# A change to a kernel

A Trainium2 kernel in Tile. Each change is traced through the code before it is run; then its result is given, and at the end why.

## The inputs

From the reference program:

~~~python
kernel_name = 'mk_macaron_d1_jaxref_r8_32f7de'
~~~

The reference program's inputs, by name, type and shape:

~~~text
L0_attn_x: float32 [8, 512, 128]
L0_attn_q_w: float32 [128, 128]
L0_attn_q_b: float32 [128]
L0_attn_kv_w: float32 [128, 256]
L0_attn_kv_b: float32 [256]
L0_attn_o_w: float32 [128, 128]
L0_attn_o_b: float32 [128]
L0_ffn_ln_gamma: float32 [128]
L0_ffn_ln_beta: float32 [128]
L0_ffn_abel_w: float32 [128, 128]
L0_ffn_abel_b: float32 [128]
L0_ffn_moe_gate_w: float32 [128, 8]
L0_ffn_moe_gate_b: float32 [8]
L0_ffn_ew1: float32 [8, 128, 256]
L0_ffn_eb1: float32 [8, 256]
L0_ffn_ew2: float32 [8, 256, 128]
L0_ffn_eb2: float32 [8, 128]
L0_ffn_gens: float32 [3, 128, 128]
L0_ffn_gc_w: float32 [256, 1]
L0_ffn_gc_b: float32 [1]
~~~

## The kernel

This version passes the check below.

~~~python
from contextlib import ExitStack
import concourse.bass as bass
import concourse.tile as tile
from concourse import mybir
from concourse.masks import make_identity
from concourse._compat import with_exitstack
F32 = mybir.dt.float32
AF = mybir.ActivationFunctionType
ALU = mybir.AluOpType
AX = mybir.AxisListType
PSUM = bass.MemoryType.PSUM
DRAM = bass.MemoryType.DRAM
P = 128
NB, S = 8, 512
TT = S // P
NH, HD = 16, 8
NG, GH = 4, 4
NE = 8
NHH = 2
NROT = 3
EPS = 1e-5
NEG = -1.0e30
SQUARINGS = 20
TAYLOR = 8
R_KEY, R_QUERY, R_MAX, R_ALL = 8, 9, 10, 32
C_GAMMA, C_BETA, C_ABEL, C_GCA, C_GCM = 0, 1, 2, 3, 4
C_QB, C_KB, C_EB1, N_COLS = 5, 9, 13, 29
W_GATE, W_VB, W_OB, W_GCB, N_ROWS = 0, 8, 136, 264, 265
@with_exitstack
def tile_macaron(
    ctx: ExitStack,
    tc: tile.TileContext,
    x: bass.AP,
    qk_w: bass.AP,
    v_w: bass.AP,
    o_w: bass.AP,
    cols: bass.AP,
    rows: bass.AP,
    gate_w: bass.AP,
    abel_w: bass.AP,
    ew1: bass.AP,
    ew2: bass.AP,
    eb2: bass.AP,
    gens: bass.AP,
    alibi_q: bass.AP,
    alibi_k: bass.AP,
    rank: bass.AP,
    out: bass.AP,
):
    nc = tc.nc
    V, A, G, T = nc.vector, nc.scalar, nc.gpsimd, nc.tensor
    const = ctx.enter_context(tc.tile_pool(name="const", bufs=1))
    stat = ctx.enter_context(tc.tile_pool(name="stat", bufs=2))
    xs = [const.tile([P, TT, P], F32, name=f"x{b}", tag=f"x{b}") for b in range(NB)]
    def load_x(b):
        nc.sync.dma_start(out=xs[b], in_=x[b].rearrange("(t p) d -> p t d", p=P))
    def load(shape, src, name):
        t = const.tile(shape, F32, name=name, tag=name)
        nc.sync.dma_start(out=t, in_=src)
        return t
    load_x(0)
    load_x(1)
    cs = load([P, N_COLS], cols, "cs")
    rw = load([P, N_ROWS], rows.partition_broadcast(P), "rw")
    rk = load([P, NE], rank.partition_broadcast(P), "rk")
    gw = load([P, NE], gate_w, "gw")
    aw = load([P, P], abel_w, "aw")
    e2b = load([NE, P], eb2, "e2b")
    gn = load([P, NROT, P], gens.rearrange("n p d -> p n d"), "gn")
    w1 = load([P, NE, NHH * P], ew1.rearrange("e d h -> d e h"), "w1")
    w2 = load([P, NE * NHH, P], ew2.rearrange("e (c p) d -> p (e c) d", p=P), "w2")
    for b in range(2, NB):
        load_x(b)
    qkw = load([P, 2, NG, P], qk_w, "qkw")
    vw = load([P, P], v_w, "vw")
    ow = load([P, P], o_w, "ow")
    aq = load([P, S], alibi_q, "aq")
    ak = load([P, NG, S], alibi_k, "ak")
    ident = const.tile([P, P], F32, name="ident", tag="ident")
    make_identity(nc, ident)
    eps_c = const.tile([P, 1], F32, name="eps_c", tag="eps_c")
    G.memset(eps_c, EPS)
    eye2 = const.tile([P, 2, P], F32, name="eye2", tag="eye2")
    for i in range(2):
        G.tensor_copy(eye2[:, i, :], ident)
    mask_q = const.tile([P, S], F32, name="mask_q", tag="mask_q")
    G.memset(mask_q, 0.0)
    G.affine_select(
        out=mask_q[:, S - P :], in_=mask_q[:, S - P :], pattern=[[-1, P]],
        compare_op=ALU.is_ge, fill=NEG, base=0, channel_multiplier=1,
    )
    mask_k = const.tile([P, 2, P], F32, name="mask_k", tag="mask_k")
    G.memset(mask_k, 0.0)
    for i in range(2):
        G.affine_select(
            out=mask_k[:, i, :], in_=mask_k[:, i, :], pattern=[[1, P]],
            compare_op=ALU.is_ge, fill=NEG, base=0, channel_multiplier=-1,
        )
    gc_b = const.tile([P, 2, P], F32, name="gc_b", tag="gc_b")
    G.memset(gc_b, 1.0)
    for i, c in enumerate((C_GCA, C_GCM)):
        G.tensor_scalar(
            gc_b[:, i, :], gc_b[:, i, :], cs[:, c : c + 1], None, ALU.mult
        )
    half_gcb = const.tile([P, 1], F32, name="half_gcb", tag="half_gcb")
    V.tensor_scalar(half_gcb, rw[:, W_GCB : W_GCB + 1], 0.5, None, ALU.mult)
    rot = const.tile([P, P], F32, name="rot", tag="rot")
    def layer_norm(src, dst, name):
        n = len(src)
        st = stat.tile([P, n * TT, 6], F32, name=f"st{name}", tag=f"st{n}")
        mv = stat.tile([P, n * TT, 2], F32, name=f"mv{name}", tag=f"mv{n}")
        rs = stat.tile([P, n * TT], F32, name=f"rs{name}", tag=f"rs{n}")
        for i in range(n):
            for t in range(TT):
                V.bn_stats(st[:, i * TT + t, :], src[i][:, t, :])
        for t in range(n * TT):
            V.bn_aggr(mv[:, t, :], st[:, t, :])
        A.activation(rs, mv[:, :, 1], AF.Sqrt, bias=eps_c)
        V.reciprocal(rs, rs)
        for i in range(n):
            for t in range(TT):
                j = i * TT + t
                V.tensor_scalar(
                    dst[i][:, t, :], src[i][:, t, :], mv[:, j, 0:1], rs[:, j : j + 1],
                    ALU.subtract, ALU.mult,
                )
    def rotation_steps(work, psum):
        b = [work.tile([P, 2, P], F32, name=f"rb{i}", tag=f"rb{i}", bufs=1) for i in range(NROT)]
        cur = [None] * NROT
        for i in range(NROT):
            V.tensor_scalar(b[i][:, 0, :], gn[:, i, :], 0.5**SQUARINGS, None, ALU.mult)
            pt = psum.tile([P, 2, P], F32, name=f"rt{i}", tag="misc")
            T.transpose(pt[:, 0, :], b[i][:, 0, :], ident)
            V.tensor_copy(b[i][:, 1, :], pt[:, 0, :])
            cur[i] = work.tile([P, 2, P], F32, name=f"rc{i}", tag=f"rc{i}")
            V.scalar_tensor_tensor(
                cur[i], b[i], 1.0 / TAYLOR, eye2, ALU.mult, ALU.add
            )
        yield
        def product(left, right, name):
            pp = psum.tile([P, 2, P], F32, name=name, tag="misc")
            for j in range(2):
                T.matmul(pp[:, j, :], left[:, 1 - j, :], right[:, j, :], start=True, stop=True)
            return pp
        for k in range(TAYLOR - 1, -SQUARINGS, -1):
            for i in range(NROT):
                old = cur[i]
                new = work.tile([P, 2, P], F32, name=f"rc{i}_{k}", tag=f"rc{i}")
                if k > 0:
                    pp = product(b[i], old, f"rp{i}_{k}")
                else:
                    pp = product(old, old, f"rp{i}_{k}")
                if k > 1:
                    V.scalar_tensor_tensor(new, pp, 1.0 / k, eye2, ALU.mult, ALU.add)
                elif k == 1:
                    V.tensor_copy(new, pp)
                else:
                    V.scalar_tensor_tensor(new, old, 2.0, pp, ALU.mult, ALU.add)
                cur[i] = new
            yield
        full = []
        for i in range(NROT):
            f = work.tile([P, 2, P], F32, name=f"rf{i}", tag=f"rc{i}")
            V.tensor_add(f, cur[i], eye2)
            full.append(f)
        acc = full[NROT - 1][:, 0, :]
        for i in range(NROT - 2, -1, -1):
            pp = psum.tile([P, P], F32, name=f"rr{i}", tag="misc")
            T.matmul(pp, full[i][:, 1, :], acc, start=True, stop=True)
            acc = rot if i == 0 else work.tile([P, P], F32, name=f"ra{i}", tag=f"ra{i}", bufs=1)
            V.tensor_copy(acc, pp)
            yield
    def feed_forward(n, last):
        with ExitStack() as ph:
            keep = ph.enter_context(tc.tile_pool(name=f"f{n}keep", bufs=4))
            two = ph.enter_context(tc.tile_pool(name=f"f{n}two", bufs=2))
            hid = ph.enter_context(tc.tile_pool(name=f"f{n}hid", bufs=5))
            route = ph.enter_context(tc.tile_pool(name=f"f{n}route", bufs=2))
            dram = ph.enter_context(tc.tile_pool(name=f"f{n}dram", bufs=4, space=DRAM))
            ps_h = ph.enter_context(tc.tile_pool(name=f"f{n}psh", bufs=3, space=PSUM))
            ps_m = ph.enter_context(tc.tile_pool(name=f"f{n}psm", bufs=2, space=PSUM))
            ps_x = ph.enter_context(tc.tile_pool(name=f"f{n}psx", bufs=3, space=PSUM))
            made = {}
            def prepare(p):
                bs = (2 * p, 2 * p + 1)
                nt = 2 * TT
                x1 = [keep.tile([P, TT, P], F32, name=f"x1_{n}_{b}", tag="x1") for b in bs]
                xh = [two.tile([P, TT, P], F32, name=f"xh_{n}_{b}", tag="xh") for b in bs]
                layer_norm([xs[b] for b in bs], x1, f"a{n}_{p}")
                layer_norm(x1, xh, f"b{n}_{p}")
                xT = []
                pl = ps_x.tile([P, nt, NE], F32, name=f"pl{n}_{p}", tag="misc")
                for i, b in enumerate(bs):
                    pt = ps_x.tile([P, TT, P], F32, name=f"pt{n}_{b}", tag="misc")
                    for t in range(TT):
                        T.transpose(pt[:, t, :], xh[i][:, t, :], ident)
                    xt = keep.tile([P, S], F32, name=f"xT{n}_{b}", tag="xT")
                    V.tensor_scalar(
                        xt, pt.rearrange("p t q -> p (t q)"),
                        cs[:, C_GAMMA : C_GAMMA + 1], cs[:, C_BETA : C_BETA + 1],
                        ALU.mult, ALU.add,
                    )
                    xT.append(xt)
                for i in range(2):
                    for t in range(TT):
                        T.matmul(
                            pl[:, i * TT + t, :], xT[i][:, t * P : (t + 1) * P], gw,
                            start=True, stop=True,
                        )
                def r3(name):
                    return route.tile([P, nt, NE], F32, name=f"{name}{n}_{p}", tag=name)
                def r2(name):
                    return route.tile([P, nt], F32, name=f"{name}{n}_{p}", tag=name)
                def wide(ap):
                    return ap.unsqueeze(2).to_broadcast([P, nt, NE])
                rank_b = rk.unsqueeze(1).to_broadcast([P, nt, NE])
                lg = r3("lg")
                V.tensor_tensor(
                    lg, pl, rw[:, W_GATE : W_GATE + NE].unsqueeze(1).to_broadcast([P, nt, NE]),
                    ALU.add,
                )
                def pick(lg, k):
                    top, hot, first = r2(f"top{k}"), r3(f"hot{k}"), r2(f"first{k}")
                    V.tensor_reduce(top, lg, AX.X, ALU.max)
                    V.tensor_tensor(hot, lg, wide(top), ALU.is_equal)
                    V.tensor_tensor(hot, hot, rank_b, ALU.mult)
                    V.tensor_reduce(first, hot, AX.X, ALU.max)
                    V.tensor_tensor(hot, hot, wide(first), ALU.is_equal)
                    return top, hot
                top1, hot1 = pick(lg, 1)
                rest = r3("rest")
                V.scalar_tensor_tensor(rest, hot1, -3.0e38, lg, ALU.mult, ALU.add)
                top2, hot2 = pick(rest, 2)
                wa, wb = r2("wa"), r2("wb")
                V.tensor_sub(wb, top2, top1)
                A.activation(wb, wb, AF.Exp)
                V.tensor_scalar_add(wa, wb, 1.0)
                V.reciprocal(wa, wa)
                V.tensor_mul(wb, wb, wa)
                V.tensor_tensor(hot1, hot1, wide(wa), ALU.mult)
                V.tensor_tensor(hot2, hot2, wide(wb), ALU.mult)
                V.tensor_add(hot1, hot1, hot2)
                for i, b in enumerate(bs):
                    pw = ps_x.tile([NE, S], F32, name=f"pw{n}_{b}", tag="misc")
                    for t in range(TT):
                        T.transpose(pw[:, t * P : (t + 1) * P], hot1[:, i * TT + t, :], ident)
                    wT = keep.tile([NE, S], F32, name=f"wT{n}_{b}", tag="wT")
                    V.tensor_copy(wT, pw)
                    wd = dram.tile([NE, S], F32, name=f"wd{n}_{b}", tag="wd")
                    nc.sync.dma_start(out=wd, in_=wT)
                    wB = two.tile([P, NE, S], F32, name=f"wB{n}_{b}", tag="wB")
                    nc.sync.dma_start(out=wB, in_=wd.partition_broadcast(P))
                    made[b] = (x1[i], xT[i], wT, wB)
            def experts(b, between):
                x1, xT, wT, wB = made[b]
                macc = ps_m.tile([P, S], F32, name=f"macc{n}_{b}", tag="macc")
                abT = two.tile([P, S], F32, name=f"abT{n}_{b}", tag="abT")
                ahead = []
                def add(e, c, hs):
                    i = e * NHH + c
                    T.matmul(macc, w2[:, i, :], hs, start=(i == 0), stop=False)
                for s in range(NE * NHH + 1):
                    e, c = divmod(s - 1, NHH)
                    hp = ps_h.tile([P, S], F32, name=f"hp{n}_{b}_{s}", tag="hp")
                    if s == 0:
                        T.matmul(hp, aw, xT, start=True, stop=True)
                        A.activation(abT, hp, AF.Gelu, bias=cs[:, C_ABEL : C_ABEL + 1])
                        continue
                    T.matmul(hp, w1[:, e, c * P : (c + 1) * P], xT, start=True, stop=True)
                    hs = hid.tile([P, S], F32, name=f"hs{n}_{b}_{s}", tag="hs")
                    k = C_EB1 + s - 1
                    A.activation(hs, hp, AF.Gelu, bias=cs[:, k : k + 1])
                    V.tensor_mul(hs, hs, wB[:, e, :])
                    ahead.append((e, c, hs))
                    if len(ahead) > 3:
                        add(*ahead.pop(0))
                    between(s)
                for a in ahead:
                    add(*a)
                T.matmul(macc, e2b, wT, start=False, stop=True)
                mo = two.tile([P, S], F32, name=f"mo{n}_{b}", tag="mo")
                A.copy(mo, macc)
                return abT, mo
            def finish(b, abT, mo):
                x1 = made[b][0]
                pm = ps_x.tile([P, S], F32, name=f"pm{n}_{b}", tag="misc")
                T.matmul(pm, rot, mo, start=True, stop=True)
                moT = two.tile([P, S], F32, name=f"moT{n}_{b}", tag="moT")
                A.copy(moT, pm)
                pz = ps_x.tile([P, S], F32, name=f"pz{n}_{b}", tag="misc")
                T.matmul(pz, gc_b[:, 0, :], abT, start=True, stop=False)
                T.matmul(pz, gc_b[:, 1, :], moT, start=False, stop=True)
                gt = two.tile([P, S], F32, name=f"gt{n}_{b}", tag="gt")
                A.activation(gt, pz, AF.Tanh, bias=half_gcb, scale=0.5)
                G.tensor_sub(moT, moT, abT)
                V.scalar_tensor_tensor(gt, gt, 1.0, moT, ALU.add, ALU.mult)
                V.scalar_tensor_tensor(gt, gt, 0.5, abT, ALU.mult, ALU.add)
                po = ps_x.tile([P, TT, P], F32, name=f"po{n}_{b}", tag="misc")
                for t in range(TT):
                    T.transpose(po[:, t, :], gt[:, t * P : (t + 1) * P], ident)
                V.tensor_add(x1, x1, po)
                V.scalar_tensor_tensor(xs[b], x1, 0.5, xs[b], ALU.mult, ALU.add)
                if last:
                    nc.sync.dma_start(
                        out=out[b].rearrange("(t p) d -> p t d", p=P), in_=xs[b]
                    )
            prepare(0)
            steps = rotation_steps(two, ps_x) if n == 0 else iter(())
            waiting = None
            for b in range(NB):
                def between(s):
                    nonlocal waiting
                    if b == 0:
                        next(steps, None)
                        next(steps, None)
                    elif s == 4 and waiting is not None:
                        finish(*waiting)
                        waiting = None
                    if s == 6 and b % 2 == 0 and b + 2 < NB:
                        prepare(b // 2 + 1)
                waiting = (b, *experts(b, between))
                for _ in steps:
                    pass
            finish(*waiting)
    def attention():
        with ExitStack() as ph:
            once = ph.enter_context(tc.tile_pool(name="aonce", bufs=1))
            two = ph.enter_context(tc.tile_pool(name="atwo", bufs=2))
            prob = ph.enter_context(tc.tile_pool(name="aprob", bufs=12))
            ps_s = ph.enter_context(tc.tile_pool(name="apss", bufs=2, space=PSUM))
            ps_y = ph.enter_context(tc.tile_pool(name="apsy", bufs=2, space=PSUM))
            ps_x = ph.enter_context(tc.tile_pool(name="apsx", bufs=2, space=PSUM))
            scale = HD**-0.5
            V.tensor_scalar(qkw[:, 0, :, :], qkw[:, 0, :, :], scale, None, ALU.mult)
            V.tensor_scalar(
                cs[:, C_QB : C_QB + NG], cs[:, C_QB : C_QB + NG], scale, None, ALU.mult
            )
            vas = [once.tile([P, TT, NH, 32], F32, name=f"va{i}", tag=f"va{i}") for i in range(2)]
            mxs = [once.tile([P, TT, P], F32, name=f"mx{i}", tag=f"mx{i}") for i in range(2)]
            for t in vas:
                G.memset(t, 0.0)
                G.memset(t[:, :, :, HD : HD + 1], 1.0)
            for t in mxs:
                G.memset(t, 0.0)
            junk = once.tile([P, S], F32, name="junk", tag="junk")
            hTs = {}
            def prepare(p):
                bs = (2 * p, 2 * p + 1)
                xh = [two.tile([P, TT, P], F32, name=f"ah{b}", tag="ah") for b in bs]
                layer_norm([xs[b] for b in bs], xh, f"c{p}")
                for i, b in enumerate(bs):
                    pt = ps_x.tile([P, TT, P], F32, name=f"apt{b}", tag="misc")
                    for t in range(TT):
                        T.transpose(pt[:, t, :], xh[i][:, t, :], ident)
                    hT = two.tile([P, S], F32, name=f"hT{b}", tag="hT", bufs=4)
                    A.copy(hT, pt.rearrange("p t q -> p (t q)"))
                    hTs[b] = hT
                    G.tensor_tensor(
                        xs[b], xs[b],
                        rw[:, W_OB : W_OB + P].unsqueeze(1).to_broadcast([P, TT, P]), ALU.add,
                    )
            def strips(b, g, side, name):
                pp = ps_x.tile([P, S], F32, name=f"{name}p{b}_{g}", tag="misc")
                T.matmul(pp, qkw[:, side, g, :], hTs[b], start=True, stop=True)
                t = two.tile([P, S], F32, name=f"{name}{b}_{g}", tag=name)
                c = (C_QB, C_KB)[side] + g
                V.scalar_tensor_tensor(
                    t, pp, cs[:, c : c + 1], aq if side == 0 else ak[:, g, :], ALU.add, ALU.add
                )
                return t
            def values(b):
                va = vas[b % 2]
                pv = ps_x.tile([P, TT, P], F32, name=f"pv{b}", tag="misc")
                for t in range(TT):
                    T.matmul(
                        pv[:, t, :], hTs[b][:, t * P : (t + 1) * P], vw, start=True, stop=True
                    )
                for t in range(TT):
                    V.tensor_tensor(
                        va[:, t, :, 0:HD],
                        pv[:, t, :].rearrange("p (h d) -> p h d", d=HD),
                        rw[:, W_VB : W_VB + P].rearrange("p (h d) -> p h d", d=HD),
                        ALU.add,
                    )
                return va
            def scores(name):
                return [
                    ps_s.tile([P, 2, S], F32, name=f"{name}{j}", tag="sc") for j in range(2)
                ]
            def maxima(b, g):
                qT = strips(b, g, 0, "qT")
                kT = strips(b, g, 1, "kT")
                mx = mxs[g % 2]
                for i in range(TT):
                    n = (i + 1) * P
                    sc = scores(f"sa{b}_{g}_{i}_")
                    for j in range(GH):
                        r = slice(32 * j, 32 * j + R_ALL)
                        T.matmul(
                            sc[j // 2][:, j % 2, :n], qT[r, i * P : n], kT[r, :n],
                            start=True, stop=True,
                        )
                    for j in range(GH):
                        c = 32 * j + R_MAX
                        V.tensor_tensor_reduce(
                            junk[:, :n], sc[j // 2][:, j % 2, :n], mask_q[:, S - n :],
                            1.0, -3.0e38, ALU.add, ALU.max, mx[:, i, c : c + 1],
                        )
                pt = ps_x.tile([P, TT, P], F32, name=f"pm{b}_{g}", tag="misc")
                for i in range(TT):
                    T.transpose(pt[:, i, :], mx[:, i, :], ident)
                qm = two.tile([P, S], F32, name=f"qm{b}_{g}", tag="qm")
                V.tensor_sub(qm, qT, pt.rearrange("p t q -> p (t q)"))
                return kT, qm
            def weighted(b, g, va, kT, qm, ys):
                py = ps_y.tile([P, S], F32, name=f"py{b}_{g}", tag="py")
                for kt in range(TT):
                    q0 = kt * P
                    n = S - q0
                    sc = scores(f"sb{b}_{g}_{kt}_")
                    for j in range(GH):
                        r = slice(32 * j, 32 * j + R_ALL)
                        T.matmul(
                            sc[j // 2][:, j % 2, :n], kT[r, q0 : q0 + P], qm[r, q0:],
                            start=True, stop=True,
                        )
                    pr = []
                    for i in range(2):
                        V.tensor_tensor(sc[i][:, :, :P], sc[i][:, :, :P], mask_k, ALU.add)
                        t = prob.tile([P, 2, S], F32, name=f"pr{b}_{g}_{kt}_{i}", tag="pr")
                        A.activation(t[:, :, :n], sc[i][:, :, :n], AF.Exp)
                        pr.append(t)
                    for j in range(GH):
                        T.matmul(
                            py[32 * j : 32 * j + 32, q0:], va[:, kt, g * GH + j, :],
                            pr[j // 2][:, j % 2, :n], start=(kt == 0), stop=(kt == TT - 1),
                        )
                yT = two.tile([P, S], F32, name=f"yT{b}_{g}", tag="yT")
                A.copy(yT, py)
                pt = ps_x.tile([P, TT, GH, 32], F32, name=f"pyt{b}_{g}", tag="misc")
                for t in range(TT):
                    T.transpose(
                        pt[:, t, :, :].rearrange("p j r -> p (j r)"),
                        yT[:, t * P : (t + 1) * P], ident,
                    )
                rc = two.tile([P, TT, GH], F32, name=f"rc{b}_{g}", tag="rc")
                V.reciprocal(rc, pt[:, :, :, HD])
                V.tensor_tensor(
                    ys[:, :, g * GH : (g + 1) * GH, :], pt[:, :, :, 0:HD],
                    rc.unsqueeze(3).to_broadcast([P, TT, GH, HD]), ALU.mult,
                )
            def project(b, ys):
                pt = ps_x.tile([P, TT, P], F32, name=f"pyT{b}", tag="misc")
                for t in range(TT):
                    T.transpose(pt[:, t, :], ys[:, t, :, :].rearrange("p h d -> p (h d)"), ident)
                yT = two.tile([P, TT, P], F32, name=f"yo{b}", tag="yo")
                A.copy(yT, pt)
                po = ps_x.tile([P, TT, P], F32, name=f"apo{b}", tag="misc")
                for t in range(TT):
                    T.matmul(po[:, t, :], yT[:, t, :], ow, start=True, stop=True)
                V.tensor_add(xs[b], xs[b], po)
            prepare(0)
            pending = None
            for b in range(NB):
                va = values(b)
                ys = two.tile([P, TT, NH, HD], F32, name=f"ys{b}", tag="ys")
                for g in range(NG):
                    kq = maxima(b, g)
                    if pending is not None:
                        pending()
                    if g == 1 and b % 2 == 0 and b + 2 < NB:
                        prepare(b // 2 + 1)
                    def pending(b=b, g=g, va=va, kq=kq, ys=ys):
                        weighted(b, g, va, *kq, ys)
                        if g == NG - 1:
                            project(b, ys)
            pending()
    feed_forward(0, False)
    attention()
    feed_forward(1, True)
def kernel(**inputs):
    import numpy as _np
    import concourse.bacc as _bacc
    import concourse.tile as _tile
    from concourse import mybir as _mybir
    from concourse.bass_utils import run_bass_kernel_spmd as _run
    i = {k.removeprefix("L0_"): _np.asarray(v) for k, v in inputs.items()}
    f32 = _np.float32
    qk_w = _np.zeros((P, 2, NG, GH, 32), f32)
    qk_w[:, 0, :, :, :HD] = i["attn_q_w"].reshape(P, NG, GH, HD)
    qk_w[:, 1, :, :, :HD] = i["attn_kv_w"][:, :P].reshape(P, NG, GH, HD)
    qk_b = _np.zeros((GH, 32, 2, NG), f32)
    qk_b[:, :HD, 0] = i["attn_q_b"].reshape(NG, GH, HD).transpose(1, 2, 0)
    qk_b[:, :HD, 1] = i["attn_kv_b"][:P].reshape(NG, GH, HD).transpose(1, 2, 0)
    cols = _np.concatenate(
        [
            i["ffn_ln_gamma"][:, None],
            i["ffn_ln_beta"][:, None],
            i["ffn_abel_b"][:, None],
            i["ffn_gc_w"][:P],
            i["ffn_gc_w"][P:],
            qk_b.reshape(P, 2 * NG),
            i["ffn_eb1"].reshape(NE * NHH, P).T,
        ],
        axis=1,
    )
    rows = _np.concatenate(
        [i["ffn_moe_gate_b"], i["attn_kv_b"][P:], i["attn_o_b"], i["ffn_gc_b"]]
    )
    at = _np.arange(S, dtype=f32)
    slope = _np.arange(1, NH + 1, dtype=f32).reshape(NG, GH).T / f32(NH)
    alibi_q = _np.zeros((GH, 32, S), f32)
    alibi_q[:, R_KEY] = 1.0
    alibi_q[:, R_QUERY] = at
    alibi_k = _np.zeros((GH, 32, NG, S), f32)
    alibi_k[:, R_KEY] = slope[:, :, None] * at
    alibi_k[:, R_QUERY] = -slope[:, :, None]
    alibi_k[:, R_MAX] = 1.0
    rank = _np.arange(NE, 0, -1, dtype=f32)
    given = {
        "x": i["attn_x"],
        "qk_w": qk_w.reshape(P, 2, NG, P),
        "v_w": i["attn_kv_w"][:, P:],
        "o_w": i["attn_o_w"],
        "cols": cols,
        "rows": rows,
        "gate_w": i["ffn_moe_gate_w"],
        "abel_w": i["ffn_abel_w"],
        "ew1": i["ffn_ew1"],
        "ew2": i["ffn_ew2"],
        "eb2": i["ffn_eb2"],
        "gens": i["ffn_gens"],
        "alibi_q": alibi_q.reshape(P, S),
        "alibi_k": alibi_k.reshape(P, NG, S),
        "rank": rank,
    }
    nc = _bacc.Bacc("TRN2", target_bir_lowering=False, num_devices=1)
    arrays, args = {}, []
    for name, a in given.items():
        a = _np.ascontiguousarray(a)
        arrays[f"in_{name}_dram"] = a
        args.append(
            nc.dram_tensor(
                f"in_{name}_dram", a.shape, _mybir.dt.from_np(a.dtype), kind="ExternalInput"
            ).ap()
        )
    args.append(
        nc.dram_tensor("out_0_dram", (NB, S, P), _mybir.dt.float32, kind="ExternalOutput").ap()
    )
    with _tile.TileContext(nc) as tc:
        tile_macaron(tc, *args)
    r = _run(nc, [arrays], core_ids=[0])
    return r.results[0]["out_0_dram"]
~~~

## The check

Each version is built for the chip and then run in the instruction-level simulator with its race detector on. The run must end, and the outputs must be finite and agree with the reference within bounds. A version can fail by a data race, a semaphore race, a deadlock, NaN or inf, wrong values, a read of memory that it has not written, or a refusal by the build. The simulator fills memory that was never written with NaN and refuses most reads of bytes that still belong to an earlier tile. Tile gives a tile its slot at its first write; tiles of one tag take their slots in the order in which the code first writes them, while other ready work may be reordered; a deadlock over slots is found when the kernel is built.

## Change 1, to the kernel above

~~~diff
--- before.py
+++ after.py
@@ -5,6 +5,7 @@
 from concourse.masks import make_identity
 from concourse._compat import with_exitstack
 F32 = mybir.dt.float32
+BF16 = mybir.dt.bfloat16
 AF = mybir.ActivationFunctionType
 ALU = mybir.AluOpType
 AX = mybir.AxisListType
@@ -83,19 +84,20 @@
     eye2 = const.tile([P, 2, P], F32, name="eye2", tag="eye2")
     for i in range(2):
         G.tensor_copy(eye2[:, i, :], ident)
-    mask_q = const.tile([P, S], F32, name="mask_q", tag="mask_q")
+    mask_q = const.tile([P, P], BF16, name="mask_q", tag="mask_q")
     G.memset(mask_q, 0.0)
     G.affine_select(
-        out=mask_q[:, S - P :], in_=mask_q[:, S - P :], pattern=[[-1, P]],
+        out=mask_q, in_=mask_q, pattern=[[-1, P]],
         compare_op=ALU.is_ge, fill=NEG, base=0, channel_multiplier=1,
     )
-    mask_k = const.tile([P, 2, P], F32, name="mask_k", tag="mask_k")
+    mask_k = const.tile([P, P], BF16, name="mask_k", tag="mask_k")
     G.memset(mask_k, 0.0)
-    for i in range(2):
-        G.affine_select(
-            out=mask_k[:, i, :], in_=mask_k[:, i, :], pattern=[[1, P]],
-            compare_op=ALU.is_ge, fill=NEG, base=0, channel_multiplier=-1,
-        )
+    G.affine_select(
+        out=mask_k, in_=mask_k, pattern=[[1, P]],
+        compare_op=ALU.is_ge, fill=NEG, base=0, channel_multiplier=-1,
+    )
+    ident_h = const.tile([P, P], BF16, name="ident_h", tag="ident_h")
+    G.tensor_copy(ident_h, ident)
     gc_b = const.tile([P, 2, P], F32, name="gc_b", tag="gc_b")
     G.memset(gc_b, 1.0)
     for i, c in enumerate((C_GCA, C_GCM)):
@@ -342,7 +344,6 @@
                 G.memset(t[:, :, :, HD : HD + 1], 1.0)
             for t in mxs:
                 G.memset(t, 0.0)
-            junk = once.tile([P, S], F32, name="junk", tag="junk")
             hTs = {}
             def prepare(p):
                 bs = (2 * p, 2 * p + 1)
@@ -401,10 +402,14 @@
                             start=True, stop=True,
                         )
                     for j in range(GH):
-                        c = 32 * j + R_MAX
-                        V.tensor_tensor_reduce(
-                            junk[:, :n], sc[j // 2][:, j % 2, :n], mask_q[:, S - n :],
-                            1.0, -3.0e38, ALU.add, ALU.max, mx[:, i, c : c + 1],
+                        T.matmul(
+                            sc[j // 2][:, j % 2, i * P : n], ident_h, mask_q,
+                            start=False, stop=True, skip_group_check=True,
+                        )
+                    cols = mx[:, i, :].rearrange("p (j r) -> p j r", r=32)
+                    for h in range(2):
+                        V.tensor_reduce(
+                            cols[:, 2 * h : 2 * h + 2, R_MAX], sc[h][:, :, :n], AX.X, ALU.max
                         )
                 pt = ps_x.tile([P, TT, P], F32, name=f"pm{b}_{g}", tag="misc")
                 for i in range(TT):
@@ -424,9 +429,13 @@
                             sc[j // 2][:, j % 2, :n], kT[r, q0 : q0 + P], qm[r, q0:],
                             start=True, stop=True,
                         )
+                    for j in range(GH):
+                        T.matmul(
+                            sc[j // 2][:, j % 2, :P], ident_h, mask_k,
+                            start=False, stop=True, skip_group_check=True,
+                        )
                     pr = []
                     for i in range(2):
-                        V.tensor_tensor(sc[i][:, :, :P], sc[i][:, :, :P], mask_k, ALU.add)
                         t = prob.tile([P, 2, S], F32, name=f"pr{b}_{g}_{kt}_{i}", tag="pr")
                         A.activation(t[:, :, :n], sc[i][:, :, :n], AF.Exp)
                         pr.append(t)
~~~

### Trace

**Step 1. Inventory of the hunks.**
- `BF16` is a new module name.
- `mask_q` becomes `[P, P]` bf16 in the const pool, with its triangle over the whole tile.
- `mask_k` becomes `[P, P]` bf16, with one triangle and no pair dimension.
- `ident_h` is a new `[P, P]` bf16 const tile, copied from `ident` on the Pool queue.
- `junk` (`[P, S]` fp32, pool `aonce`) goes.
- In `maxima`, four `tensor_tensor_reduce` become four accumulating matmuls into the `sc` banks, plus two `tensor_reduce` into `mx` through a local name `cols`.
- In `weighted`, two Vector adds on `sc` become four accumulating matmuls.

**Step 2. Names and first writers.** `BF16` is set at module level. `ident_h` is filled by `G.tensor_copy(ident_h, ident)`, and `ident` is filled by `make_identity` earlier. Both masks are entirely memset before the in-place `affine_select`. The old slice `mask_q[:, S - n :]` occurred only in the replaced reduce, `mask_k` only in the removed add, and `junk` only in the removed reduce. Assigning `cols` makes it local to `maxima`; the parameter `cols` is read earlier by `load([P, N_COLS], cols, "cs")` in the outer function, so that load is untouched.

**Step 3. Do the bf16 values survive?** `NEG` is -1.0e30. The bf16 exponent range is that of fp32, so it rounds to a finite number near -1e30. The identity holds 1 and 0, both exact. A product is 1 × -1e30, or 0 × a finite number, which is a zero. No inf enters, so 0 × inf cannot arise. Both matmul operands are bf16, and the output is fp32 in PSUM, which is the legal target.

**Step 4. Orientation.** A matmul computes `lhsT.T @ rhs`. With `ident_h` as the stationary operand, out[m, n] = mask[m, n].
- In `maxima`, partitions are queries of block i. The pattern `[[-1, P]]` with multiplier 1 keeps p - c >= 0, so key <= query. The target is `i * P : n`, 128 columns: i=0 gives 0:128, i=1 gives 128:256, i=3 gives 384:512. The old slice of width n also had its triangle in its last 128 columns and zeros before them.
- In `weighted`, partitions are keys and columns are queries from q0. The kept part is c - p >= 0, and the target is `:P`, the diagonal block. For kt=3, n=128 and the mask covers all of it.

The positions match the old ones.

**Step 5. Does `start=False` add to the score, or overwrite it?** Each `sc` tile is `[P, 2, S]` fp32, 4 KiB per partition, so index `j % 2` selects a 2 KiB bank. The four heads have four separate banks: tile 0 banks 0 and 1, tile 1 banks 0 and 1. The score matmul for j has `start=True`: it clears the bits of its own bank only, then sets columns `:n` on all four quadrants. The Trainium skill's PSUM page says a matmul without that flag adds where the bit is set. Columns `i*P:n` and `:P` both lie inside `:n`. No later `start=True` reaches the same bank before the mask, because the other three heads have other banks. The earlier `stop=True` has no observable effect on the bits by that page, and the new call passes `skip_group_check=True` for a group reopened after its stop. The result is score plus mask, in fp32.

**Step 6. Could two TensorE writes collide in one bank?** The score matmul for head j uses rows 32j to 32j+31, a 32-row tile at (32j, 0). The mask matmul contracts over 128 rows into the same bank. The PSUM page warns about different row tiles writing one bank at the same time. Trip i=0 issues S0, S1, S2, S3, M0, M1, M2, M3. M0 shares bank 0 with S0, but M0 occupies every row group, including row group 0, so it is not on a disjoint set of rows that could stream alongside S0. The page's collision measurement concerns different row tiles of one tiling mode. Here one tile contains the other, and the Trainium skill's TensorE page has matmuls starting and ending in program order. Among S0 to S3, which can be concurrent, the banks differ. M0 to M3 are full-array matmuls in separate banks. This remains the least comfortable access, because the skill does not treat a 32-row tile followed by a 128-row one explicitly.

**Step 7. The reduce.** `sc[h][:, :, :n]` is `[P, 2, n]`; reducing over X gives `[P, 2]`. The output is `cols[:, 2h:2h+2, R_MAX]`: for h=0 columns 10 and 42, for h=1 columns 74 and 106. The old ones were 32j + 10 for j = 0..3, the same four. Head j sits in `sc[j // 2][:, j % 2]`, and h with inner index j % 2 agrees. One PSUM input with an SBUF output is legal on VectorE. Every column `:n` of both banks was written by the scores. Other columns of `mx` stay zero from the memset, so the transpose reads no fresh memory.

**Step 8. Downstream values.** In `qm`, row R_MAX becomes 0 - max, and `alibi_k` has 1 in that row, so the second score is s - max. Kept entries are at most about 0. Masked ones are about -1e30, and Exp gives 0. The diagonal entry of each query is kept, so the denominator in column `HD` is positive. No reciprocal meets zero.

**Step 9. Ordering across engines and slots.** `tensor_reduce` and `A.activation` read banks last written by the mask matmuls; Tile tracks that access and places the waits. The removed Vector add took its own waits with it, and Exp now depends on TensorE directly. PSUM use is unchanged: 2 × 2 banks for `sc`, 2 for `py`, 2 for `misc`, which is 8. A trip takes two `sc` slots, both released by the reduces or the Exps, none of which waits on a later `sc` tile. No cycle forms.

**Step 10. Space and operand rules.** SBUF shrinks: the masks and `junk` lose more than the 256 bytes per partition that `ident_h` adds. Pool touches only SBUF. The moving width is 128, within one bank, and both operands start at partition 0.

**Step 11. Weighing.** Nothing found turns values wrong or leaves an access unordered. The riskiest new access is the full-array mask matmul into the bank just written by a 32-row tile. It is closed by the mask matmul's use of all rows together with in-order matmul completion, and its addition is secured by `start=True` over `:n` in the same bank. A residual doubt sits on how row tiles are checked and on the group-check option. The forecast is a pass.

Verdict before the run: it passes the check (chance of passing: 86 in 100).

### Result

The version passed the check.

## Why change 1 passed

A near version produced NaN or inf:

~~~text
NonfiniteError: dt.float32@sb0_2_0_1_2669_set:[[1024, 128], [1, 1024]]_acted has 43 nonfinite elements, 0.032806396484375%
~~~

From that version to this one:

~~~diff
--- before.py
+++ after.py
@@ -90,4 +90,10 @@
         out=mask_q, in_=mask_q, pattern=[[-1, P]],
         compare_op=ALU.is_ge, fill=NEG, base=0, channel_multiplier=1,
+    )
+    mask_k = const.tile([P, P], BF16, name="mask_k", tag="mask_k")
+    G.memset(mask_k, 0.0)
+    G.affine_select(
+        out=mask_k, in_=mask_k, pattern=[[1, P]],
+        compare_op=ALU.is_ge, fill=NEG, base=0, channel_multiplier=-1,
     )
     ident_h = const.tile([P, P], BF16, name="ident_h", tag="ident_h")
@@ -424,12 +430,13 @@
                             start=True, stop=True,
                         )
+                    for j in range(GH):
+                        T.matmul(
+                            sc[j // 2][:, j % 2, :P], ident_h, mask_k,
+                            start=False, stop=True, skip_group_check=True,
+                        )
                     pr = []
                     for i in range(2):
                         t = prob.tile([P, 2, S], F32, name=f"pr{b}_{g}_{kt}_{i}", tag="pr")
                         A.activation(t[:, :, :n], sc[i][:, :, :n], AF.Exp)
-                        G.affine_select(
-                            out=t[:, :, :P], in_=t[:, :, :P], pattern=[[0, 2], [1, P]],
-                            compare_op=ALU.is_ge, fill=0.0, base=0, channel_multiplier=-1,
-                        )
                         pr.append(t)
                     for j in range(GH):
~~~

The easiest place to break is the Exp in `weighted`: masked entries must be hugely negative before `A.activation(t[:, :, :n], sc[i][:, :, :n], AF.Exp)`.

The maximum in `qm` covers only keys up to the query, since `maxima` masks the rest. The code's ALiBi term is slope × (key − query), from `alibi_k[:, R_KEY]` and `alibi_k[:, R_QUERY]`, so it grows for future keys. The largest slope is 16/16 = 1, and a diagonal block reaches a distance of 127. fp32 exp overflows near 88.7 (arithmetic), so an unmasked future key can give inf.

The near version lacks the `mask_k` matmuls and zeroes those entries only afterwards, with `G.affine_select`. Its message names an `_acted` fp32 tensor of 128 by 1024 with 43 nonfinite elements. The name `sb0_2_0_1` is the one that `scores(f"sb{b}_{g}_{kt}_")` gives to the second `sc` tile of b = 0, g = 2, kt = 0 (n = 512), which only this Exp activates; its steeper slope is 12/16, so its bias reaches about 95; 43 of 131072 is the printed 0.0328 %.

Here `sc[j // 2][:, j % 2, :P], ident_h, mask_k` with `start=False` adds about -1e30 first. By the PSUM page a matmul without `first_mm` adds where the bit is set; the score matmul's `start=True` covers `:n`, which includes `:P`, in that head's own bank.

The trace in hindsight. The forecast was right. Steps 5 and 8 decide it: the mask is added to the score, and "Masked ones are about -1e30, and Exp gives 0". Step 8 did not ask what Exp would give without the mask, with future biases up to 127, so the largest risk was closed without being named. Step 11 ranked the 32-row tile followed by the full-array matmul first; the near version's evidence lies elsewhere. The pass settles the doubt over `skip_group_check=True` and the accumulation for the simulator and build. How a 32-row tile followed by a 128-row one behaves on a chip stays open (not run there).

To carry over. When a causal mask is moved around an Exp whose maximum covers only the kept keys, check that the mask is added before the Exp, and compute the largest unmasked exponent, position bias included.
